# A change to a kernel

A Trainium2 kernel in raw Bass. Each change is traced through the code before it is run; then its result is given, and at the end why.

## The inputs

From the reference program:

~~~python
kernel_name = 'mk_gnn_preln_d2_gnn_r8_da5cb5'
_drawn_inputs = setup_inputs
def setup_inputs(seed: int=0):
    np.random.seed(seed)
    _w = jnp.asarray
    def _rec_inputs():
        import jax
        import jax.numpy as jnp
        _gk = jax.random.key(seed)
        x = -0.0001006 + 1 * jax.random.normal(jax.random.fold_in(_gk, 1), (6250, 96), jnp.float32)
        src = jax.random.randint(jax.random.fold_in(_gk, 2), (100000,), 0, 6250, jnp.int32)
        dst = jnp.minimum((6250 * jax.random.uniform(jax.random.fold_in(_gk, 3), (100000,)) ** 2.0).astype(jnp.int32), 49999)
        _o = jnp.argsort(dst, stable=True)
        src = src[_o]
        dst = dst[_o]
        return (x, src, dst)
    x, src, dst = _rec_inputs()
    def _L0_gnn_setup():
        import jax, jax.numpy as jnp
        import numpy as np
        N_NODES = 6250
        N_EDGES = 100000
        IN_FEATS = 96
        OUT_FEATS = 96
        EPS = 1e-08
        key = jax.random.key(seed)
        k1, k2, k3, k4, k5 = jax.random.split(key, 5)
        feat = jax.random.normal(k1, (N_NODES, IN_FEATS), dtype=jnp.float32)
        src = jax.random.randint(k2, (N_EDGES,), 0, N_NODES, dtype=jnp.int32)
        dst = jax.random.randint(k3, (N_EDGES,), 0, N_NODES, dtype=jnp.int32)
        edge_index = jnp.stack([src, dst], axis=0)
        gain = float(np.sqrt(2.0))
        bound = gain * float(np.sqrt(6.0 / (IN_FEATS + OUT_FEATS)))
        W_self = jax.random.uniform(k4, (OUT_FEATS, IN_FEATS), minval=-bound, maxval=bound, dtype=jnp.float32)
        W_neigh = jax.random.uniform(k5, (OUT_FEATS, IN_FEATS), minval=-bound, maxval=bound, dtype=jnp.float32)
        return {'feat': feat, 'edge_index': edge_index, 'W_self': W_self, 'W_neigh': W_neigh}
    _L0_gnn_all = _L0_gnn_setup()
    _L0_gnn_in = {k: v for k, v in _L0_gnn_all.items() if k in ('W_self', 'W_neigh')}
    del _L0_gnn_all
    def _L1_gnn_setup():
        import jax, jax.numpy as jnp
        import numpy as np
        N_NODES = 6250
        N_EDGES = 100000
        D_MODEL = 96
        HEADS = 4
        key = jax.random.key(seed)
        ks = jax.random.split(key, 6)
        scale = 1.0 / np.sqrt(D_MODEL)
        return {'embeds': jax.random.normal(ks[0], (N_NODES, D_MODEL), dtype=jnp.float32), 'qW': jax.random.normal(ks[1], (D_MODEL, D_MODEL), dtype=jnp.float32) * scale, 'kW': jax.random.normal(ks[2], (D_MODEL, D_MODEL), dtype=jnp.float32) * scale, 'vW': jax.random.normal(ks[3], (D_MODEL, D_MODEL), dtype=jnp.float32) * scale, 'rows': jax.random.randint(ks[4], (N_EDGES,), 0, N_NODES, dtype=jnp.int32), 'cols': jax.random.randint(ks[5], (N_EDGES,), 0, N_NODES, dtype=jnp.int32)}
    _L1_gnn_all = _L1_gnn_setup()
    _L1_gnn_in = {k: v for k, v in _L1_gnn_all.items() if k in ('qW', 'kW', 'vW')}
    del _L1_gnn_all
    return {'x': x, 'src': src, 'dst': dst, 'L0_gnn_W_self': _L0_gnn_in['W_self'], 'L0_gnn_W_neigh': _L0_gnn_in['W_neigh'], 'L1_gnn_qW': _L1_gnn_in['qW'], 'L1_gnn_kW': _L1_gnn_in['kW'], 'L1_gnn_vW': _L1_gnn_in['vW']}
def setup_inputs(seed=0):
    import zlib
    import numpy as np
    out = dict(_drawn_inputs(seed))
    spreads = {}
    factors = {}
    for name, (base, spread) in spreads.items():
        noise = np.random.default_rng([zlib.crc32(name.encode()), seed]).standard_normal(out[name].shape)
        drawn = base * np.exp(spread * noise) if base else spread * noise
        out[name] = jnp.asarray(drawn.astype(out[name].dtype))
    for name, factor in factors.items():
        out[name] = (out[name] * factor).astype(out[name].dtype)
    return out
~~~

## The kernel

This version passes the check below. Parts that the changes do not touch are left out, as marked.

~~~python
import concourse.bass as bass
from concourse import mybir
from contextlib import ExitStack
P = 128
N_NODES = 6250
N_EDGES = 100000
D = 96
HEADS = 4
DH = D // HEADS
EPS_LN = 1e-5
EPS = 1e-8
NB = -(-N_NODES // P)
NPAD = NB * P
TAIL = N_NODES - (NB - 1) * P
BLK = -(-(-(-N_EDGES // P)) // P)
GT = 4
RAWT = -(-(-(-N_EDGES // P)) // GT) * GT
RAW_GROUPS = RAWT // GT
RING = 4
# ... lines 20 to 34 left out
assert A_GROUPS % RING == B_GROUPS % RING == C_GROUPS % RING == 0 and COLS <= BLK * P
W0 = D + 1
SPLIT = 3 * D + 2
MID, LOW = D + 1, 2 * D + 1
# ... lines 39 to 44 stand in the diff
    def __init__(self, name, sem, key, other, unit_shift, units, lists, unit_bucket):
        self.key, self.other = key, other
        self.unit_shift, self.units, self.tiles = unit_shift, units, (units << unit_shift) // P
# ... lines 48 to 64 left out
def gnn_program(nc, x, src, dst, w_self, w_neigh, qw, kw, vw, h_table, kv_table, out):
# ... lines 66 to 68 left out
    X = mybir.AxisListType.X
    with ExitStack() as ctx:
        def sb(name, shape, dt):
            return ctx.enter_context(nc.sbuf_tensor(name, shape, dt))
        def sem(name):
            return ctx.enter_context(nc.semaphore(name))
# ... lines 75 to 79 left out
        ident = sb("ident", [P, P], f32)
        before = sb("before", [P, P], f32)
# ... lines 82 to 84 left out
        eps_col = sb("eps_col", [P, 1], f32)
        w_rows = sb("w_rows", [D, 2, D], f32)
        w_in = sb("w_in", [D, 2, D], f32)
        w_qkv = sb("w_qkv", [D, 3 * D], f32)
# ... lines 89 to 111 left out
        xs = sb("xs", [P, NB, D], f32)
        h = sb("h", [P, NB, D], f32)
        work = sb("work", [P, NB, D], f32)
        parts = sb("parts", [P, NB, SPLIT], bf16)
        stat = sb("stat", [P, NB], f32)
        stat2 = sb("stat2", [P, NB], f32)
        acc = sb("acc", [P, NB + 1, W1], f32)
        rec = sb("rec", [P, NB, HEADS], f32)
# ... lines 120 to 122 left out
        hot = sb("hot", [P, RING, GT, P], f32)
        hot_t = sb("hot_t", [P, 2, GT, P], bf16)
        prod = sb("prod", [P, GT, D], f32)
        score = sb("score", [P, 2, GT * HEADS], f32)
        weighted = sb("weighted", [P, 2, GT, W1], f32)
        node_t = sb("node_t", [D, 2, NT7, P], f32)
        flat = lambda t: t.rearrange("p a f -> p (a f)")
        flat3 = lambda t: t.rearrange("p a b f -> p (a b f)")
        raw = flat3(hot[:, :, :, :])[:, 0:2 * BLK * P].bitcast(i32).rearrange("p (k b e) -> p k b e", k=2, b=BLK)
        raw_f = flat3(msg[:, :, :, :])[:, 0:2 * BLK * P].rearrange("p (k b e) -> p k b e", k=2, b=BLK)
# ... lines 133 to 139 stand in the diff
        ints = flat(work[:, :, :])[:, 4 * CPAD:4 * CPAD + TILES0].bitcast(i32)
        bucket = flat(work[:, :, :])[:, 4 * CPAD + TILES0:4 * CPAD + TILES0 + COLS // 2].bitcast(f16)
        past_end = hot_tile[:, 0, 0, :]
        g_span = units_f[0:BLK, 0:1]
        psA = ctx.enter_context(nc.psum_tensor("psA", [P, 2 * HALF], f32))
        psB = ctx.enter_context(nc.psum_tensor("psB", [P, 2 * HALF], f32))
        psC = ctx.enter_context(nc.psum_tensor("psC", [P, 2 * HALF], f32))
        psD = ctx.enter_context(nc.psum_tensor("psD", [P, 2 * HALF], f32))
        BK0 = Bucketing("bk0", sem, edge_dst, edge_src, 9, GROUPS0, (idx0, local0), window[:, 0, :])
        BK1 = Bucketing("bk1", sem, edge_src, edge_dst, 7, TILES1, (idx1, local1), bucket1[:, :])
# ... lines 150 to 156 stand in the diff
        s_dve = sem("s_dve")
        s_raw_f = sem("s_raw_f")
        s_edge_t = sem("s_edge_t")
# ... lines 160 to 170 stand in the diff
        s_tile_ends_t = sem("s_tile_ends_t")
        s_windows = sem("s_windows")
# ... lines 173 to 178 left out
        s_gathered0 = [sem(f"s_gathered0_{i}") for i in range(RING)]
        s_gathered1 = [sem(f"s_gathered1_{i}") for i in range(RING)]
# ... lines 181 to 194 stand in the diff
        s_hot_t = sem("s_hot_t")
        s_hot_t_in = sem("s_hot_t_in")
# ... lines 197 to 202 left out
        s_out_ready = sem("s_out_ready")
        s_out = sem("s_out")
        block = ctx.enter_context(nc.Block())
        def wait(eng, semaphore, value):
            if not isinstance(value, int) or value > 0:
                eng.wait_ge(semaphore, value)
# ... lines 209 to 219 left out
        def unpack(eng, regs, packed):
            for g, reg in enumerate(regs):
                if g:
                    eng.reg_alu(reg, packed, 6 * g, ALU.logical_shift_right)
# ... lines 224 to 263 stand in the diff
            nc.gpsimd.iota(iota_i, [[1, TILES0]], base=0, channel_multiplier=0).then_inc(s_iota, 1)
            goal = pool.alloc_register("staged_goal")
            def gather(staged, gathered, lo, hi, table, rows):
                with pool.Fori(lo // RING, hi // RING):
                    for u in range(RING):
                        pool.wait_ge(staged, goal)
                        pool.reg_add(goal, goal, 1)
                        for g in range(GT):
# ... lines 272 to 283 stand in the diff
            gather(s_staged1, s_gathered1, 0, GROUPS1, kv_table, msg)
# ... lines 285 to 295 stand in the diff
                act.wait_ge(b.cols_staged, m + 1)
                act.wait_ge(b.hot_rows, m + 1)
                act.wait_ge(b.scattered, m + 1)
                for c in range(CC):
                    for part in range(2):
                        last = nc.scalar.mul(code_row[:, slot % 2, c, part, :], hot_row[:, slot % 2, c, :],
                                             cols_stage[:, slot, c, 2 + part:3 + part])
                last.then_inc(b.code_rows, 1)
# ... lines 304 to 307 left out
            def code_steps(b, m, slot):
                code_chunk(b, m, slot)
                copy(cols_stage[:, (slot + 2) % 4, :, :], cols[:, bass.ds(m * CC + 2 * CC, CC), :]).then_inc(b.cols_staged, 1)
            def stage_lists(idx, local, n, u, staged):
                copy(loc_stage[:, u, :], local[:, bass.ds(n * GT, GT)])
                copy(idx_stage[:, u, :], idx[:, bass.ds(n * GT, GT)]).then_inc(staged, 1)
# ... lines 314 to 322 stand in the diff
                with act.Fori(0, CHUNKS // 4) as i:
                    for c in range(4):
# ... lines 325 to 338 left out
                    restage0(n, u)
            with act.If_ne(r, 0):
# ... lines 341 to 363 stand in the diff
            def hot_t_out(n, u):
                act.wait_ge(s_hot_t, n + 1)
                wait(act, s_q_edge, n - 1)
                copy(hot_t[:, u % 2, :, :], bank(psA, u % 2).rearrange("p (g e) -> p g e", g=GT)).then_inc(s_hot_t_in, 1)
            def attend_step(n, u):
                act.wait_ge(s_clipped, n + 1)
                wait(act, s_summed1, n - 1)
# ... lines 371 to 379 left out
        def _(dve):
            V = nc.vector
            chain = [0]
            def link(ins, semaphore=s_dve, count=chain):
# ... lines 384 to 391 stand in the diff
            V.memset(eps_col[:, :], EPS_LN)
            V.memset(parts[:, :, D:MID], 1.0)
            V.memset(parts[:, :, SPLIT - 1:SPLIT], 0.0)
# ... lines 395 to 402 left out
            link(V.tensor_copy(iota_f[:, :], iota_i[:, 0:P]))
            V.tensor_copy(iota_b[:, :], iota_i[:, 0:2 * P])
# ... lines 405 to 430 stand in the diff
            dsts = raw_f[:, 1, :, :]
            tile_ends = base[:, 0:2 * BLK].rearrange("p (k b) -> p k b", k=2)
            filled = scan[:, 0:BLK * P].rearrange("p (b e) -> p b e", b=BLK)
            V.tensor_reduce(tile_ends[:, 0, :], dsts, X, ALU.max)
            link(V.tensor_scalar(filled, dsts, 0.0, float(2 * NPAD), ALU.is_lt, ALU.mult))
            link(V.tensor_tensor(filled, filled, dsts, ALU.add))
            V.tensor_reduce(tile_ends[:, 1, :], filled, X, ALU.min).then_inc(s_tile_ends, 1)
            for k, (e, ps) in enumerate(((edge_src, psB), (edge_dst, psC))):
                dve.wait_ge(s_edge_t, k + 1)
                V.tensor_copy(e[:, :], ps[:, 0:BLK * P]).then_inc(s_edge, 1)
            dve.wait_ge(s_w_t, 1)
            V.tensor_copy(w_in[:, :, :], psD[0:D, HALF:HALF + 2 * D].rearrange("p (w f) -> p w f", w=2)).then_inc(s_w_ready, 1)
            dve.wait_ge(s_tile_ends_t, 1)
            G = P // GT
            g_max, g_min = position[0:BLK, 0:G], position[0:BLK, G:2 * G]
            gi_max, gi_min = ints[0:BLK, G:2 * G], ints[0:BLK, 0:G]
            V.tensor_reduce(g_max, psD[0:BLK, 0:P].rearrange("p (g t) -> p g t", t=GT), X, ALU.max)
            link(V.tensor_reduce(g_min, psD[0:BLK, P:2 * P].rearrange("p (g t) -> p g t", t=GT), X, ALU.min))
            V.tensor_copy(gi_max, g_max)
            link(V.tensor_copy(gi_min, g_min))
            V.tensor_scalar(gi_max, gi_max, 7, None, ALU.arith_shift_right)
            link(V.tensor_scalar(gi_min, gi_min, 7, None, ALU.arith_shift_right))
            link(V.tensor_scalar(gi_min, gi_min, NB - 1.0, None, ALU.min))
            link(V.tensor_tensor(g_max, gi_max, gi_min, ALU.subtract))
            V.tensor_scalar(gi_max, g_max, 0.0, None, ALU.is_gt).then_inc(s_windows, 1)
            link(V.tensor_reduce(g_min[:, 0:1], g_max, X, ALU.max))
            V.tensor_scalar(g_span, g_min[:, 0:1], 1.0, None, ALU.is_gt).then_inc(s_windows, 1)
            dve.wait_ge(s_window_all, 1)
            V.tensor_scalar(slow[:, :], psD[0:1, HALF:HALF + 1], 1.0, None, ALU.mult).then_inc(s_wide, 1)
            dve.wait_ge(s_window_row, 32)
            V.tensor_copy(scan[0:1, 0:BLK * G], window[0:1, 0, 0:BLK * G]).then_inc(s_window_f, 1)
            V.scalar_tensor_tensor(window[0:1, 0, 0:BLK * G], window[0:1, 1, 0:BLK * G], float(NEXT), window[0:1, 0, 0:BLK * G], ALU.mult, ALU.add)
            V.tensor_scalar(idx0[:, 0:RAWT], edge_src[:, 0:RAWT], 0.0, None, ALU.max)
            dve.wait_ge(s_window_all, 2)
            V.scalar_tensor_tensor(
# ... lines 466 to 471 stand in the diff
                do(V.tensor_copy(wi, keys))
                do(V.tensor_scalar(wi, wi, 7, None, ALU.arith_shift_right))
# ... lines 474 to 477 left out
                do(V.scalar_tensor_tensor(w, position[:, :], -1024.0, others, ALU.mult, ALU.add))
                do(V.tensor_scalar(cols[:, 0:COLS, 3], w, 1.0 / 1024.0, None, ALU.mult))
                do(V.scalar_tensor_tensor(w, bucket[:, :], -float(P), keys, ALU.mult, ALU.add))
                do(V.tensor_scalar(w, w, 1.0, 8.0, ALU.add, ALU.mult))
                do(V.tensor_tensor(cols[:, 0:COLS, 2], w, position[:, :], ALU.add))
                do(V.memset(position[:, :], 0.0))
            def count_bucket(b, k, do):
                do(V.tensor_scalar(mask[:, :], bucket[:, :], iota_f[:, bass.ds(k, 1)], None, ALU.is_equal, ALU.add,
                                   accum_out=counts[:, bass.ds(k, 1)]))
            def bucket_starts(b, do):
# ... lines 488 to 492 left out
                V.tensor_tensor_scan(units_end[:, :], ones[:, 0:NB], units_f[:, :], 0.0, ALU.mult, ALU.add).then_inc(b.units_end, 1)
# ... lines 494 to 516 left out
            def hot_chunk(b, m, slot):
                dve.wait_ge(b.cols_staged, m + 1)
                dve.wait_ge(b.scattered, m + 1)
                for c in range(CC):
                    last = V.tensor_scalar(hot_row[:, slot % 2, c, :], iota_h[:, 0:P], cols_stage[:, slot, c, 0:1], None, ALU.is_equal)
                last.then_inc(b.hot_rows, 1)
                for c in range(CC):
                    last = V.tensor_scalar(hot_tile[:, slot % 2, c, 0:b.tiles], iota_h[:, 0:b.tiles], cols_stage[:, slot, c, 1:2], None, ALU.is_equal)
                last.then_inc(b.hot_tiles, 1)
            def decode(b, do):
                code = scan[:, 0:b.tiles].bitcast(i32)
                wi = ints[:, 0:b.tiles]
                dve.wait_ge(b.code, 1)
                dve.wait_ge(b.cols_staged, CHUNKS + 2)
                do(V.tensor_scalar(code, psA[:, 0:b.tiles], 1024.0, None, ALU.mult))
                do(V.tensor_scalar(wi, code, 13, None, ALU.arith_shift_right))
                V.tensor_scalar(b.other_idx[:, 0:b.tiles], code, 8191, None, ALU.bitwise_and)
                V.tensor_scalar(b.local[:, 0:b.tiles], wi, -1.0, None, ALU.add).then_inc(b.lists, 1)
            r = is_slow(dve, "dve_slow")
            dve.wait_ge(s_lists0, 1)
            with dve.If_ne(r, 0):
                chain0 = [0]
                do = lambda ins: link(ins, BK0.step, chain0)
                codes(BK0, do)
# ... lines 541 to 595 left out
            V.memset(acc[:, 0:half, :], 0.0).then_inc(s_added0, 1)
            V.memset(acc[:, half:, :], 0.0).then_inc(s_added0, 1)
# ... lines 598 to 609 left out
            link(V.scalar_tensor_tensor(packed, tiles_of[:, :, 3], float(NEXT), tiles_of[:, :, 2], ALU.mult, ALU.add))
            link(V.scalar_tensor_tensor(packed, packed, float(NEXT), tiles_of[:, :, 1], ALU.mult, ALU.add))
            link(V.scalar_tensor_tensor(packed, packed, float(NEXT), tiles_of[:, :, 0], ALU.mult, ALU.add))
            place_bucket(BK1, 0, link)
            group_steps(A, B, lambda n, u: place_bucket(BK1, n - (A - 1), link), 4)
            rows_and_tiles(BK1, link)
# ... lines 616 to 623 left out
            decode(BK1, link)
# ... lines 625 to 656 stand in the diff
                if g == 0:
                    dve.wait_ge(s_staged1, n + 1)
                ins = V.tensor_scalar(hot[:, u % RING, g, :], iota_f[:, :], loc_stage[:, u % RING, g:g + 1], None, ALU.is_equal)
                if g == GT - 1:
                    ins.then_inc(s_hot1, 1)
            def add1_tile(n, u, g):
                b = dve.snap(tile_regs[g], min_val=0, max_val=NB - 1)
                sums = flat(acc[:, bass.ds(b, 1), :])
                if g == 0:
                    dve.wait_ge(s_summed1, n + 1)
                wait(dve, s_added1, n * GT + g)
                V.tensor_tensor(sums, sums, bank(psC, u % 2)[:, g * W1:(g + 1) * W1], ALU.add).then_inc(s_added1, 1)
# ... lines 669 to 673 left out
            def attend_step(n, u):
# ... lines 675 to 677 left out
                link(V.tensor_tensor(prod[:, :, :], bank(psB, u % 2)[:, 0:GT * D].rearrange("p (g f) -> p g f", g=GT),
                                     msg[:, u, :, 0:D], ALU.mult))
                link(V.tensor_reduce(score[:, u % 2, :], prod[:, :, :].rearrange("p g (h d) -> p (g h) d", d=DH), X, ALU.add))
# ... lines 681 to 686 left out
                wait(dve, s_summed1, n - 1)
                V.tensor_tensor(weighted[:, u % 2, :, 0:D].rearrange("p g (h d) -> p g h d", h=HEADS),
                                msg[:, u, :, D:2 * D].rearrange("p g (h d) -> p g h d", h=HEADS),
                                weighted[:, u % 2, :, D:W1].unsqueeze(3).to_broadcast([P, GT, HEADS, DH]),
                                ALU.mult).then_inc(s_weighted, 1)
# ... lines 692 to 698 stand in the diff
                hot1_tile(1, 1, g)
# ... lines 700 to 708 left out
                add1_tile(GROUPS1 - 1, RING - 1, g)
# ... lines 710 to 720 stand in the diff
            T = nc.tensor.transpose
            pe.wait_ge(s_const, 1)
            pe.wait_ge(s_w_in, 80)
            for k in range(2):
                last = T(psD[0:D, HALF + k * D:HALF + (k + 1) * D], w_rows[:, k, :], ident[0:D, 0:D])
            last.then_inc(s_w_t, 1)
            pe.wait_ge(s_raw_f, 1)
            for k, ps in ((0, psB), (1, psC)):
                for b in range(BLK):
                    last = T(ps[:, b * P:(b + 1) * P], raw_f[:, k, b, :], ident[:, :])
                last.then_inc(s_edge_t, 1)
            pe.wait_ge(s_tile_ends, 1)
            for k in range(2):
                last = T(psD[0:BLK, k * P:(k + 1) * P], base[:, k * BLK:(k + 1) * BLK], ident[:, :])
            last.then_inc(s_tile_ends_t, 1)
            pe.wait_ge(s_w_ready, 1)
            pe.wait_ge(s_windows, 2)
            mm(psD[0:1, HALF:HALF + 1], ones[0:BLK, 0:1], g_span, start=True, stop=True).then_inc(s_window_all, 1)
            pe.wait_ge(s_window_f, 1)
            mm(psD[:, 0:BLK * P // GT], ones[0:1, :], scan[0:1, 0:BLK * P // GT], start=True, stop=True).then_inc(s_window_all, 1)
            def bucket_totals(b):
                pe.wait_ge(b.counts, 1)
                mm(psD[:, 0:NB], before[:, :], counts[:, :], start=True, stop=True)
                mm(psD[:, NB:2 * NB], ones[:, :], counts[:, :], start=True, stop=True).then_inc(b.totals, 1)
                pe.wait_ge(b.units_end, 1)
                mm(psD[0:NB, HALF:HALF + 1], units_end[0:1, :], ones[0:1, 0:1], start=True, stop=True).then_inc(b.end_t, 1)
                pe.wait_ge(b.past_end, 1)
                for lo, hi in halves(b.units):
                    last = mm(psC[0:1, lo:hi], ones_h[0:NB, :], past_end[0:NB, lo:hi], start=True, stop=True)
                last.then_inc(b.unit_bucket_sum, 1)
            def start_scatter(b):
                for lo, hi in halves(b.tiles):
                    mm(psA[:, lo:hi], zeros_h[:, :], iota_h[:, lo:hi], start=True, stop=False).then_inc(b.scattered, 1)
            def scatter_chunk(b, m, slot):
                pe.wait_ge(b.hot_tiles, m + 1)
                pe.wait_ge(b.code_rows, m + 1)
                for c in range(CC):
                    for part in range(2):
                        for lo, hi in halves(b.tiles):
                            last = mm(psA[:, lo:hi], code_row[:, slot % 2, c, part, :], hot_tile[:, slot % 2, c, lo:hi],
                                      start=False, stop=False)
                last.then_inc(b.scattered, 1)
            def end_scatter(b):
                for lo, hi in halves(b.tiles):
                    last = mm(psA[:, lo:hi], zeros_h[:, :], iota_h[:, lo:hi], start=False, stop=True)
                last.then_inc(b.code, 1)
# ... lines 767 to 777 left out
            def sum0_half(n, u, half):
                o = bank(psB, u % 2)[:, half * P:half * P + W0]
                for g in range(GT):
                    for k, (lo, hi) in enumerate(((0, W0), (MID, MID + D), (LOW, LOW + D))):
                        last = mm(o[:, 0:hi - lo], hot0[:, u, g, half * P:(half + 1) * P], msg0[:, u, g, lo:hi],
# ... lines 783 to 807 left out
            with pe.If_ne(r, 0):
                with pe.Fori(C // RING, GROUPS0 // RING) as i:
# ... lines 810 to 841 stand in the diff
                pe.reg_load(q_packed, packed1[0:1, bass.ds(n, 1)])
                unpack(pe, q_regs, q_packed)
            def transpose_hot(n, u):
                pe.wait_ge(s_hot1, n + 1)
                wait(pe, s_hot_t_in, n - 1)
                for g in range(GT):
                    last = T(bank(psA, u % 2)[:, g * P:(g + 1) * P], hot[:, u % RING, g, :], ident[:, :])
                last.then_inc(s_hot_t, 1)
            def q_of_edges(n, u):
                pe.wait_ge(s_hot_t_in, n + 1)
                wait(pe, s_clipped, n - 1)
                for g in range(GT):
                    b = pe.snap(q_regs[g], min_val=0, max_val=NB - 1)
                    for k in range(3):
                        last = mm(bank(psB, u % 2)[:, g * D:(g + 1) * D], hot_t[:, u % 2, g, :],
                                  flat(parts[:, bass.ds(b, 1), k * D:(k + 1) * D]), start=(k == 0), stop=(k == 2))
                last.then_inc(s_q_edge, 1)
            def sum_weighted(n, u):
                pe.wait_ge(s_weighted, n + 1)
                wait(pe, s_added1, (n - 1) * GT)
                for g in range(GT):
                    last = mm(bank(psC, u % 2)[:, g * W1:(g + 1) * W1], hot[:, u, g, :], weighted[:, u % 2, g, :], start=True, stop=True)
# ... lines 864 to 870 stand in the diff
            def attend_step(n, u):
# ... lines 872 to 876 left out
def kernel(x, src, dst, L0_gnn_W_self, L0_gnn_W_neigh, L1_gnn_qW, L1_gnn_kW, L1_gnn_vW):
# ... lines 878 to 887 left out
    h_table = nc.dram_tensor("h_table", (NPAD, SPLIT), mybir.dt.bfloat16, kind="Internal").ap()
    kv_table = nc.dram_tensor("kv_table", (NPAD, 2 * D), mybir.dt.float32, kind="Internal").ap()
# ... lines 890 to 893 left out
~~~

## The check

Each version is built for the chip and then run in the instruction-level simulator with its race detector on. The run must end, and the outputs must be finite and agree with the reference within bounds. A version can fail by a data race, a semaphore race, a deadlock, NaN or inf, wrong values, a read of memory that it has not written, or a refusal by the build. The simulator fills memory that was never written with NaN and refuses most reads of bytes that still belong to an earlier tile. The race detector takes semaphore waits and drains, with what follows from them, as order. Queue order serves between TensorE's matmuls and transposes, except in the row-tile case below; on another engine it does not order a compute instruction's write after an earlier compute instruction's read, whatever the distance. It also counts as data races, when nothing orders them, two engines on one PSUM bank and 32-partition quadrant, reads included; two matmuls from different row tiles of one tiling mode into one bank and quadrant; and two Pool instructions in which different Q7 cores both read or both write the same 16 partitions, the cores being counted from each operand's start partition. A wait on an engine's compute instruction covers its earlier compute instructions. Most reads of SBUF or PSUM bytes last written under another tensor's name are refused, padding included.

## Change 1, to the kernel above

~~~diff
--- before.py
+++ after.py
@@ -39,6 +39,7 @@
 W1 = D + HEADS
 NT7 = 7
 STEPS7 = NB // NT7
+LOADS = ((0, 2), (2, 5), (5, STEPS7))
 HALF = 512
 assert NB <= NEXT and GT * 6 <= 24 and NB % NT7 == 0 and max(TILES0, TILES1) <= 2 * HALF
 class Bucketing:
@@ -133,7 +134,7 @@
         iota_i = flat3(msg[:, :, :, :])[:, 2 * BLK * P:2 * BLK * P + TILES0].bitcast(i32)
         msg0 = flat3(msg[:, :, :, :])[:, 0:RING * GT * SPLIT // 2].bitcast(bf16).rearrange("p (r g f) -> p r g f", r=RING, g=GT)
         hot0 = flat3(hot[:, :, :, :]).bitcast(bf16).rearrange("p (r g e) -> p r g e", r=RING, g=GT)
-        node_stage = flat3(hot[:, :, :, :])[:, 0:2 * NT7 * D].rearrange("p (k t f) -> p k t f", k=2, t=NT7)
+        mean_t = flat3(hot[:, :, :, :])[0:D, 0:2 * NT7 * P].rearrange("p (k t e) -> p k t e", k=2, t=NT7)
         kv_stage = flat3(msg[:, :, :, :])[:, 0:4 * NT7 * D].rearrange("p (k t f) -> p k t f", k=2, t=NT7)
         CPAD = COLS + 2 * CC
         cols = flat(work[:, :, :])[:, 0:4 * CPAD].rearrange("p (t c) -> p t c", c=4)
@@ -150,7 +151,7 @@
         s_raw_set = sem("s_raw_set")
         s_edges_in = sem("s_edges_in")
         s_x_set = sem("s_x_set")
-        s_x_in = sem("s_x_in")
+        s_x_in = [sem(f"s_x_in{i}") for i in range(len(LOADS))]
         s_w_in = sem("s_w_in")
         s_iota = sem("s_iota")
         s_const = sem("s_const")
@@ -160,11 +161,16 @@
         s_edge = sem("s_edge")
         s_w_t = sem("s_w_t")
         s_w_ready = sem("s_w_ready")
+        s_row_sum = sem("s_row_sum")
         s_centred = sem("s_centred")
         s_squared = sem("s_squared")
         s_var = sem("s_var")
         s_sd = sem("s_sd")
+        s_rstd = sem("s_rstd")
         s_h = sem("s_h")
+        s_high = sem("s_high")
+        s_rest = sem("s_rest")
+        s_mid = sem("s_mid")
         s_parts = sem("s_parts")
         s_h_table = sem("s_h_table")
         s_tile_ends = sem("s_tile_ends")
@@ -181,14 +187,16 @@
         s_hot0 = sem("s_hot0")
         s_summed0 = sem("s_summed0")
         s_added0 = sem("s_added0")
-        s_neigh = sem("s_neigh")
-        s_node_staged = sem("s_node_staged")
+        s_mean = sem("s_mean")
         s_node_t = sem("s_node_t")
         s_node_t_in = sem("s_node_t_in")
         s_dense = sem("s_dense")
         s_x1 = sem("s_x1")
-        s_kv = sem("s_kv")
-        s_q = sem("s_q")
+        s_q_made = sem("s_q_made")
+        s_kv_made = sem("s_kv_made")
+        s_kv_low = sem("s_kv_low")
+        s_kv_high = sem("s_kv_high")
+        s_residual = sem("s_residual")
         s_kv_table = [sem(f"s_kv_table{i}") for i in range(2)]
         s_staged1 = sem("s_staged1")
         s_hot1 = sem("s_hot1")
@@ -224,40 +232,59 @@
                 eng.reg_alu(reg, reg if g else packed, NEXT - 1, ALU.bitwise_and)
         bank = lambda ps, k: ps[:, k * HALF:(k + 1) * HALF]
         halves = lambda n: ((0, HALF), (HALF, n)) if n > HALF else ((0, n),)
+        tiles_of_step = lambda i: slice(i * NT7, (i + 1) * NT7)
         PER = HALF // D
         A, B, C = A_GROUPS, A_GROUPS + B_GROUPS, RAW_GROUPS
         @block.sync
         def _(sp):
+            by_tile = lambda t: t.rearrange("(t p) f -> p t f", p=P)
+            def rows_of(a, b, each):
+                whole = min(b * NT7, NB - 1)
+                each(slice(a * NT7 * P, whole * P), slice(a * NT7, whole))
+                if b == STEPS7:
+                    each(slice(whole * P, N_NODES), None)
             full = (BLK - 1) * P * P
             rows = (N_EDGES - full) // P
             rest = N_EDGES - full - rows * P
-            sp.wait_ge(s_x_set, 1)
-            sp.dma_start(xs[:, 0:NB - 1, :], x[0:(NB - 1) * P, :].rearrange("(t p) f -> p t f", p=P)).then_inc(s_x_in, 16)
-            sp.dma_start(xs[0:TAIL, NB - 1, :], x[(NB - 1) * P:N_NODES, :]).then_inc(s_x_in, 16)
             sp.wait_ge(s_raw_set, 1)
             for k, e in enumerate((src, dst)):
                 sp.dma_start(raw[:, k, 0:BLK - 1, :], e[0:full].rearrange("(b p e) -> p b e", p=P, e=P)).then_inc(s_edges_in, 16)
                 sp.dma_start(raw[0:rows, k, BLK - 1, :], e[full:full + rows * P].rearrange("(p e) -> p e", e=P)).then_inc(s_edges_in, 16)
                 sp.dma_start(raw[rows:rows + 1, k, BLK - 1, 0:rest], e[full + rows * P:N_EDGES].rearrange("(p e) -> p e", p=1)).then_inc(s_edges_in, 16)
+            sp.wait_ge(s_x_set, 1)
+            for c, (a, b) in enumerate(LOADS):
+                def load(rows, tiles):
+                    if tiles:
+                        sp.dma_start(xs[:, tiles, :], by_tile(x[rows, :])).then_inc(s_x_in[c], 16)
+                    else:
+                        sp.dma_start(xs[0:TAIL, NB - 1, :], x[rows, :]).then_inc(s_x_in[c], 16)
+                rows_of(a, b, load)
             sp.dma_start(w_rows[:, 0, :], w_self).then_inc(s_w_in, 16)
             sp.dma_start(w_rows[:, 1, :], w_neigh).then_inc(s_w_in, 16)
             for k, w in enumerate((qw, kw, vw)):
                 sp.dma_start(w_qkv[:, k * D:(k + 1) * D], w).then_inc(s_w_in, 16)
-            sp.wait_ge(s_parts, 1)
-            sp.dma_start(h_table.rearrange("(t p) f -> p t f", p=P), parts[:, :, :]).then_inc(s_h_table, 16)
             sp.wait_ge(s_windows, 1)
             for k in range(2):
                 sp.dma_start(window[0:1, k, 0:BLK * P // GT], ints[0:BLK, k * P // GT:(k + 1) * P // GT]).then_inc(s_window_row, 16)
-            for i in range(STEPS7):
-                sp.wait_ge(s_kv, i + 1)
-                sp.dma_start(kv_table[i * NT7 * P:(i + 1) * NT7 * P, :].rearrange("(t p) f -> p t f", p=P), kv_stage[:, i % 2, :, :]).then_inc(s_kv_table[i % 2], 16)
-            sp.wait_ge(s_out_ready, 1)
-            sp.dma_start(out[0:(NB - 1) * P, :].rearrange("(t p) f -> p t f", p=P), work[:, 0:NB - 1, :]).then_inc(s_out, 16)
-            sp.dma_start(out[(NB - 1) * P:N_NODES, :], work[0:TAIL, NB - 1, :]).then_inc(s_out, 16)
-            sp.wait_ge(s_h_table, 16)
+            for a, b in LOADS:
+                sp.wait_ge(s_parts, b)
+                sp.dma_start(by_tile(h_table[a * NT7 * P:b * NT7 * P, :]), parts[:, a * NT7:b * NT7, :]).then_inc(s_h_table, 16)
+            for i in range(STEPS7):
+                sp.wait_ge(s_kv_low, i + 1)
+                sp.wait_ge(s_kv_high, i + 1)
+                sp.dma_start(by_tile(kv_table[i * NT7 * P:(i + 1) * NT7 * P, :]), kv_stage[:, i % 2, :, :]).then_inc(s_kv_table[i % 2], 16)
+            for i in range(STEPS7):
+                sp.wait_ge(s_out_ready, i + 1)
+                def store(rows, tiles):
+                    if tiles:
+                        sp.dma_start(by_tile(out[rows, :]), work[:, tiles, :]).then_inc(s_out, 16)
+                    else:
+                        sp.dma_start(out[rows, :], work[0:TAIL, NB - 1, :]).then_inc(s_out, 16)
+                rows_of(i, i + 1, store)
+            sp.wait_ge(s_h_table, 16 * len(LOADS))
             for j in range(2):
                 sp.wait_ge(s_kv_table[j], 16 * len(range(j, STEPS7, 2)))
-            sp.wait_ge(s_out, 32)
+            sp.wait_ge(s_out, 16 * (STEPS7 + 1))
         @block.gpsimd
         def _(pool):
             nc.gpsimd.iota(iota_part_i[:, :], [[0, 1]], base=0, channel_multiplier=1).then_inc(s_iota, 1)
@@ -272,12 +299,25 @@
                             nc.gpsimd.indirect_dma_start(
                                 rows[:, u, g, :], None, table,
                                 bass.IndirectOffsetOnAxis(ap=idx_stage[:, u, g:g + 1], axis=0)).then_inc(gathered[u], 16)
-            pool.wait_ge(s_h_table, 16)
+            def low_part(k, i, low):
+                t = tiles_of_step(i)
+                pool.wait_ge(s_mid, k * STEPS7 + i + 1)
+                nc.gpsimd.tensor_tensor(parts[:, t, low:low + D], work[:, t, :], parts[:, t, low - D:low], ALU.subtract).then_inc(s_parts, 1)
+            for i in range(STEPS7):
+                low_part(0, i, LOW)
+            pool.wait_ge(s_h_table, 16 * len(LOADS))
             pool.reg_mov(goal, 1)
             gather(s_staged0, s_gathered0, 0, RAW_GROUPS, h_table, msg0)
             r = is_slow(pool, "pool_slow")
             with pool.If_ne(r, 0):
                 gather(s_staged0, s_gathered0, RAW_GROUPS, GROUPS0, h_table, msg0)
+            for i in range(STEPS7):
+                t = tiles_of_step(i)
+                pool.wait_ge(s_h, STEPS7 + i + 1)
+                nc.gpsimd.tensor_tensor(xs[:, t, :], xs[:, t, :], h[:, t, :], ALU.add).then_inc(s_residual, 1)
+                if i:
+                    low_part(1, i - 1, 2 * D)
+            low_part(1, STEPS7 - 1, 2 * D)
             for j in range(2):
                 pool.wait_ge(s_kv_table[j], 16 * len(range(j, STEPS7, 2)))
             pool.reg_mov(goal, 1)
@@ -285,11 +325,15 @@
         @block.scalar
         def _(act):
             copy = nc.scalar.copy
-            def layer_norm_part(k):
-                act.wait_ge(s_centred, k + 1)
-                nc.scalar.activation(h[:, :, :], work[:, :, :], ACT.Square).then_inc(s_squared, 1)
-                act.wait_ge(s_var, k + 1)
-                nc.scalar.activation(stat2[:, :], stat[:, :], ACT.Sqrt, bias=eps_col[:, :], scale=1.0 / D).then_inc(s_sd, 1)
+            def square(k, i):
+                act.wait_ge(s_centred, k * STEPS7 + i + 1)
+                nc.scalar.activation(h[:, tiles_of_step(i), :], work[:, tiles_of_step(i), :], ACT.Square).then_inc(s_squared, 1)
+            def deviation(k):
+                act.wait_ge(s_var, (k + 1) * STEPS7)
+                nc.scalar.activation(stat[:, :], stat2[:, :], ACT.Sqrt, bias=eps_col[:, :], scale=1.0 / D).then_inc(s_sd, 1)
+            def mid_part(k, i, mid):
+                act.wait_ge(s_rest, k * STEPS7 + i + 1)
+                copy(parts[:, tiles_of_step(i), mid:mid + D], work[:, tiles_of_step(i), :]).then_inc(s_mid, 1)
             def stage_cols(b, m, slot):
                 copy(cols_stage[:, slot, :, :], cols[:, bass.ds(m * CC, CC), :]).then_inc(b.cols_staged, 1)
             def code_chunk(b, m, slot):
@@ -314,9 +358,16 @@
             def restage0(n, u):
                 act.wait_ge(s_summed0, n + 1)
                 stage_lists(idx0, local0, n + RING, u, s_staged0)
-            act.wait_ge(s_x_in, 32)
             act.wait_ge(s_const, 1)
-            layer_norm_part(0)
+            for i in range(STEPS7):
+                square(0, i)
+            deviation(0)
+            for i in range(STEPS7):
+                act.wait_ge(s_h, i + 1)
+                copy(parts[:, tiles_of_step(i), 0:D], h[:, tiles_of_step(i), :]).then_inc(s_high, 1)
+                if i:
+                    mid_part(0, i - 1, MID)
+            mid_part(0, STEPS7 - 1, MID)
             r = is_slow(act, "act_slow")
             with act.If_ne(r, 0):
                 start_codes(BK0)
@@ -341,23 +392,35 @@
                 with act.Fori(C // RING, GROUPS0 // RING) as i:
                     for u in range(RING):
                         restage0(i * RING + u, u)
-            act.wait_ge(s_neigh, 1)
-            for i in range(STEPS7):
-                wait(act, s_node_t, i)
-                copy(node_stage[:, 0, :, :], h[:, i * NT7:(i + 1) * NT7, :])
-                copy(node_stage[:, 1, :, :], work[:, i * NT7:(i + 1) * NT7, :]).then_inc(s_node_staged, 1)
-                act.wait_ge(s_node_t, i + 1)
-                wait(act, s_dense, i)
-                copy(node_t[:, 0, :, :], psA[0:D, 0:NT7 * P].rearrange("p (t e) -> p t e", t=NT7)).then_inc(s_node_t_in, 1)
-            act.wait_ge(s_x1, STEPS7)
-            layer_norm_part(1)
-            act.wait_ge(s_h, 2)
-            for i in range(STEPS7):
-                wait(act, s_node_t, STEPS7 + i)
-                copy(node_stage[:, 0, :, :], h[:, i * NT7:(i + 1) * NT7, :]).then_inc(s_node_staged, 1)
+            transposed = lambda ps: ps[0:D, 0:NT7 * P].rearrange("p (t e) -> p t e", t=NT7)
+            for i in range(STEPS7 + 2):
+                if i < STEPS7:
+                    act.wait_ge(s_node_t, i + 1)
+                    wait(act, s_dense, i - 1)
+                    copy(node_t[:, i % 2, :, :], transposed(psA))
+                    copy(mean_t[:, i % 2, :, :], transposed(psB)).then_inc(s_node_t_in, 1)
+                if i >= 2:
+                    square(1, i - 2)
+            deviation(1)
+            def h1_t_out(i):
                 act.wait_ge(s_node_t, STEPS7 + i + 1)
-                wait(act, s_dense, STEPS7 + i)
-                copy(node_t[:, 0, :, :], psA[0:D, 0:NT7 * P].rearrange("p (t e) -> p t e", t=NT7)).then_inc(s_node_t_in, 1)
+                wait(act, s_kv_made, i - 1)
+                copy(node_t[:, i % 2, :, :], transposed(psA)).then_inc(s_node_t_in, 1)
+            h1_t_out(0)
+            for i in range(STEPS7):
+                if i + 1 < STEPS7:
+                    h1_t_out(i + 1)
+                act.wait_ge(s_q_made, i + 1)
+                for k, (a, b) in enumerate(((0, PER), (PER, NT7))):
+                    last = copy(parts[:, i * NT7 + a:i * NT7 + b, 0:D], bank(psB, k)[:, 0:(b - a) * D].rearrange("p (t f) -> p t f", f=D))
+                last.then_inc(s_high, 1)
+                act.wait_ge(s_kv_made, i + 1)
+                if i >= 2:
+                    act.wait_ge(s_kv_table[i % 2], 16 * (i // 2))
+                for k in range(2):
+                    last = copy(kv_stage[:, i % 2, 2 * k:2 * k + 2, :], bank(psC, k)[:, 0:4 * D].rearrange("p (t f) -> p t f", f=2 * D))
+                last.then_inc(s_kv_low, 1)
+                mid_part(1, i, D)
             act.wait_ge(BK1.lists, 1)
             for n in range(RING):
                 stage_lists(idx1, local1, n, n, s_staged1)
@@ -384,8 +447,8 @@
                 count[0] = count[0] + 1
                 ins.then_inc(semaphore, 1)
                 dve.wait_ge(semaphore, count[0])
+            V.memset(raw[:, :, BLK - 1, :], -1).then_inc(s_raw_set, 1)
             V.memset(xs[:, NB - 1, :], 0.0).then_inc(s_x_set, 1)
-            V.memset(raw[:, :, BLK - 1, :], -1).then_inc(s_raw_set, 1)
             V.memset(ones[:, :], 1.0)
             V.memset(ones_h[:, :], 1.0)
             V.memset(zeros_h[:, :], 0.0)
@@ -405,26 +468,24 @@
             V.tensor_copy(iota_h[:, :], iota_i[:, :])
             V.tensor_scalar(before[:, :], iota_f[:, :], iota_part[:, :], None, ALU.is_gt)
             V.tensor_scalar(ident[:, :], iota_f[:, :], iota_part[:, :], None, ALU.is_equal).then_inc(s_const, 1)
-            bc = lambda ap, n: ap.unsqueeze(2).to_broadcast([P, NB, n])
-            def layer_norm(k, source):
-                link(V.tensor_reduce(stat[:, :], source[:, :, :], X, ALU.add))
-                link(V.tensor_scalar(stat[:, :], stat[:, :], 1.0 / D, None, ALU.mult))
-                V.tensor_tensor(work[:, :, :], source[:, :, :], bc(stat[:, :], D), ALU.subtract).then_inc(s_centred, 1)
-                dve.wait_ge(s_squared, k + 1)
-                V.tensor_reduce(stat[:, :], h[:, :, :], X, ALU.add).then_inc(s_var, 1)
+            over = lambda ap: ap.unsqueeze(2).to_broadcast([P, NT7, D])
+            def row_sum(k, i):
+                V.tensor_reduce(stat[:, tiles_of_step(i)], xs[:, tiles_of_step(i), :], X, ALU.add).then_inc(s_row_sum, 1)
+            def centre(k, i):
+                t = tiles_of_step(i)
+                dve.wait_ge(s_row_sum, k * STEPS7 + i + 1)
+                V.scalar_tensor_tensor(work[:, t, :], over(stat[:, t]), -1.0 / D, xs[:, t, :], ALU.mult, ALU.add).then_inc(s_centred, 1)
+            def variance(k, i):
+                t = tiles_of_step(i)
+                dve.wait_ge(s_squared, k * STEPS7 + i + 1)
+                V.tensor_reduce(stat2[:, t], h[:, t, :], X, ALU.add).then_inc(s_var, 1)
+            def inverse_deviation(k):
                 dve.wait_ge(s_sd, k + 1)
-                link(V.reciprocal(stat[:, :], stat2[:, :]))
-                link(V.tensor_tensor(work[:, :, :], work[:, :, :], bc(stat[:, :], D), ALU.mult))
-                V.tensor_scalar(h[:, :, :], work[:, :, :], 0.0, None, ALU.max).then_inc(s_h, 1)
-                dve.wait_ge(s_h, k + 1)
-            def split(source, mid, low):
-                link(V.tensor_copy(parts[:, :, 0:D], source[:, :, :]))
-                link(V.tensor_tensor(work[:, :, :], source[:, :, :], parts[:, :, 0:D], ALU.subtract))
-                link(V.tensor_copy(parts[:, :, mid:mid + D], work[:, :, :]))
-                return V.tensor_tensor(parts[:, :, low:low + D], work[:, :, :], parts[:, :, mid:mid + D], ALU.subtract)
-            dve.wait_ge(s_x_in, 32)
-            layer_norm(0, xs)
-            split(h, MID, LOW).then_inc(s_parts, 1)
+                V.reciprocal(stat2[:, :], stat[:, :]).then_inc(s_rstd, 1)
+                dve.wait_ge(s_rstd, k + 1)
+            def normalise(i):
+                t = tiles_of_step(i)
+                V.scalar_tensor_tensor(h[:, t, :], work[:, t, :], 0.0, over(stat2[:, t]), ALU.max, ALU.mult).then_inc(s_h, 1)
             dve.wait_ge(s_edges_in, 96)
             V.tensor_copy(raw_f, raw).then_inc(s_raw_f, 1)
             dve.wait_ge(s_raw_f, 1)
@@ -466,6 +527,24 @@
                 local0[:, 0:RAWT].rearrange("p (g t) -> p g t", t=GT),
                 psD[:, 0:RAW_GROUPS].unsqueeze(2).to_broadcast([P, RAW_GROUPS, GT]), -float(P),
                 edge_dst[:, 0:RAWT].rearrange("p (g t) -> p g t", t=GT), ALU.mult, ALU.add).then_inc(s_lists0, 1)
+            for i in range(STEPS7 + 3):
+                for c, (a, b) in enumerate(LOADS):
+                    if i == a:
+                        dve.wait_ge(s_x_in[c], 32 if b == STEPS7 else 16)
+                if i < STEPS7:
+                    row_sum(0, i)
+                if 1 <= i <= STEPS7:
+                    centre(0, i - 1)
+                if i >= 3:
+                    variance(0, i - 3)
+            inverse_deviation(0)
+            normalise(0)
+            for i in range(STEPS7):
+                if i + 1 < STEPS7:
+                    normalise(i + 1)
+                t = tiles_of_step(i)
+                dve.wait_ge(s_high, i + 1)
+                V.tensor_tensor(work[:, t, :], h[:, t, :], parts[:, t, 0:D], ALU.subtract).then_inc(s_rest, 1)
             def codes(b, do):
                 keys, others = b.key[:, 0:COLS], b.other[:, 0:COLS]
                 w, wi = scan[:, 0:COLS], ints[:, 0:COLS]
@@ -625,32 +704,45 @@
             dve.wait_ge(BK1.lists, 1)
             deg = acc[:, 0:NB, D:W0].rearrange("p t o -> p (t o)")
             link(V.tensor_scalar(stat[:, :], deg, EPS, None, ALU.add))
-            link(V.reciprocal(stat[:, :], stat[:, :]))
-            link(V.tensor_scalar(work[:, :, :], acc[:, 0:NB, 0:D], EPS, None, ALU.add))
-            V.tensor_tensor(work[:, :, :], work[:, :, :], bc(stat[:, :], D), ALU.mult).then_inc(s_neigh, 1)
-            for i in range(STEPS7):
-                dve.wait_ge(s_node_t, i + 1)
-                wait(dve, s_dense, i)
-                V.tensor_copy(node_t[:, 1, :, :], psB[0:D, 0:NT7 * P].rearrange("p (t e) -> p t e", t=NT7)).then_inc(s_node_t_in, 1)
+            link(V.reciprocal(stat2[:, :], stat[:, :]))
+            def mean(i):
+                t = tiles_of_step(i)
+                V.scalar_tensor_tensor(work[:, t, :], acc[:, t, 0:D], EPS, over(stat2[:, t]), ALU.add, ALU.mult).then_inc(s_mean, 1)
+            def add_x1(i):
                 dve.wait_ge(s_dense, i + 1)
                 for k, (a, b) in enumerate(((0, PER), (PER, NT7))):
                     xt = xs[:, i * NT7 + a:i * NT7 + b, :]
-                    last = V.tensor_tensor(xt, xt, bank(psC, k)[:, 0:(b - a) * D].rearrange("p (t f) -> p t f", f=D), ALU.add)
+                    last = V.tensor_tensor(xt, xt, bank((psC, psD)[i % 2], k)[:, 0:(b - a) * D].rearrange("p (t f) -> p t f", f=D), ALU.add)
                 last.then_inc(s_x1, 1)
-            dve.wait_ge(s_x1, STEPS7)
-            layer_norm(1, xs)
-            for i in range(STEPS7):
-                dve.wait_ge(s_dense, STEPS7 + i + 1)
+            for i in range(STEPS7):
+                mean(i)
+            for i in range(STEPS7 + 3):
+                if i < STEPS7:
+                    add_x1(i)
+                if 1 <= i <= STEPS7:
+                    centre(1, i - 1)
+                if i < STEPS7:
+                    dve.wait_ge(s_x1, i + 1)
+                    row_sum(1, i)
+                if i >= 3:
+                    variance(1, i - 3)
+            inverse_deviation(1)
+            normalise(0)
+            for i in range(STEPS7):
+                if i + 1 < STEPS7:
+                    normalise(i + 1)
+                dve.wait_ge(s_high, STEPS7 + i + 1)
+                for k, (a, b) in enumerate(((0, PER), (PER, NT7))):
+                    t = slice(i * NT7 + a, i * NT7 + b)
+                    last = V.tensor_tensor(work[:, t, :], bank(psB, k)[:, 0:(b - a) * D].rearrange("p (t f) -> p t f", f=D), parts[:, t, 0:D], ALU.subtract)
+                last.then_inc(s_rest, 1)
+                dve.wait_ge(s_kv_made, i + 1)
                 if i >= 2:
                     dve.wait_ge(s_kv_table[i % 2], 16 * (i // 2))
-                for k, (a, b) in enumerate(((0, PER), (PER, NT7))):
-                    V.tensor_copy(work[:, i * NT7 + a:i * NT7 + b, :], bank(psB, k)[:, 0:(b - a) * D].rearrange("p (t f) -> p t f", f=D))
-                for k in range(4):
-                    a, b = 2 * k, min(2 * k + 2, NT7)
-                    last = V.tensor_copy(kv_stage[:, i % 2, a:b, :], bank(psC if k < 2 else psD, k % 2)[:, 0:(b - a) * 2 * D].rearrange("p (t f) -> p t f", f=2 * D))
-                last.then_inc(s_kv, 1)
-            dve.wait_ge(s_kv, STEPS7)
-            split(work, D, 2 * D).then_inc(s_q, 1)
+                for k in range(2):
+                    a, b = 2 * k + 4, min(2 * k + 6, NT7)
+                    last = V.tensor_copy(kv_stage[:, i % 2, a:b, :], bank(psD, k)[:, 0:(b - a) * 2 * D].rearrange("p (t f) -> p t f", f=2 * D))
+                last.then_inc(s_kv_high, 1)
             link(V.memset(acc[:, :, :], 0.0))
             tile_regs = [dve.alloc_register(f"tile_bucket{g}") for g in range(GT)]
             def hot1_tile(n, u, g):
@@ -692,7 +784,8 @@
                 load_buckets(n)
             def arrived(n, u):
                 return (n - u) * (16 * GT // RING) + 16 * GT
-            dve.wait_ge(s_q, 1)
+            dve.wait_ge(s_kv_high, STEPS7)
+            dve.wait_ge(s_kv_low, STEPS7)
             for g in range(GT):
                 hot1_tile(0, 0, g)
             for g in range(GT):
@@ -710,11 +803,16 @@
             dve.wait_ge(s_added1, TILES1)
             link(V.tensor_scalar(rec[:, :, :], acc[:, 0:NB, D:W1], EPS, None, ALU.add))
             link(V.reciprocal(rec[:, :, :], rec[:, :, :]))
-            V.tensor_tensor(xs[:, :, :], xs[:, :, :], h[:, :, :], ALU.add)
-            link(V.tensor_tensor(work[:, :, :].rearrange("p t (h d) -> p t h d", h=HEADS),
-                                 acc[:, 0:NB, 0:D].rearrange("p t (h d) -> p t h d", h=HEADS),
-                                 rec[:, :, :].unsqueeze(3).to_broadcast([P, NB, HEADS, DH]), ALU.mult))
-            V.tensor_tensor(work[:, :, :], work[:, :, :], xs[:, :, :], ALU.add).then_inc(s_out_ready, 1)
+            dve.wait_ge(s_residual, STEPS7)
+            by_head = lambda t: t.rearrange("p t (h d) -> p t h d", h=HEADS)
+            def scale_sums(i):
+                t = tiles_of_step(i)
+                link(V.tensor_tensor(by_head(work[:, t, :]), by_head(acc[:, t, 0:D]),
+                                     rec[:, t, :].unsqueeze(3).to_broadcast([P, NT7, HEADS, DH]), ALU.mult))
+            for i in range(STEPS7):
+                scale_sums(i)
+                t = tiles_of_step(i)
+                V.tensor_tensor(work[:, t, :], work[:, t, :], xs[:, t, :], ALU.add).then_inc(s_out_ready, 1)
         @block.tensor
         def _(pe):
             mm = nc.tensor.matmul
@@ -810,32 +908,45 @@
                     for u in range(RING):
                         sum_group0(i * RING + u, u)
             pe.wait_ge(BK1.lists, 1)
-            for i in range(STEPS7):
-                pe.wait_ge(s_node_staged, i + 1)
-                wait(pe, s_node_t_in, 2 * i)
-                for k, ps in ((0, psA), (1, psB)):
+            def transpose_h_mean(i):
+                pe.wait_ge(s_mean, i + 1)
+                wait(pe, s_node_t_in, i)
+                for source, ps in ((h, psA), (work, psB)):
                     for t in range(NT7):
-                        last = T(ps[0:D, t * P:(t + 1) * P], node_stage[:, k, t, :], ident[:, :])
+                        last = T(ps[0:D, t * P:(t + 1) * P], source[:, i * NT7 + t, :], ident[:, :])
                 last.then_inc(s_node_t, 1)
-                pe.wait_ge(s_node_t_in, 2 * (i + 1))
-                wait(pe, s_x1, i)
+            transpose_h_mean(0)
+            for i in range(STEPS7):
+                if i + 1 < STEPS7:
+                    transpose_h_mean(i + 1)
+                pe.wait_ge(s_node_t_in, i + 1)
+                wait(pe, s_x1, i - 1)
                 for t in range(NT7):
-                    o = bank(psC, t // PER)[:, (t % PER) * D:(t % PER + 1) * D]
-                    mm(o, node_t[:, 0, t, :], w_in[:, 0, :], start=True, stop=False)
-                    last = mm(o, node_t[:, 1, t, :], w_in[:, 1, :], start=False, stop=True)
+                    o = bank((psC, psD)[i % 2], t // PER)[:, (t % PER) * D:(t % PER + 1) * D]
+                    mm(o, node_t[:, i % 2, t, :], w_in[:, 0, :], start=True, stop=False)
+                    last = mm(o, mean_t[:, i % 2, t, :], w_in[:, 1, :], start=False, stop=True)
                 last.then_inc(s_dense, 1)
-            for i in range(STEPS7):
-                pe.wait_ge(s_node_staged, STEPS7 + i + 1)
+            def transpose_h1(i):
+                pe.wait_ge(s_h, STEPS7 + i + 1)
+                pe.wait_ge(s_node_t_in, STEPS7 + i)
                 for t in range(NT7):
-                    last = T(psA[0:D, t * P:(t + 1) * P], node_stage[:, 0, t, :], ident[:, :])
+                    last = T(psA[0:D, t * P:(t + 1) * P], h[:, i * NT7 + t, :], ident[:, :])
                 last.then_inc(s_node_t, 1)
-                pe.wait_ge(s_node_t_in, 2 * STEPS7 + i + 1)
-                wait(pe, s_kv, i)
+            transpose_h1(0)
+            for i in range(STEPS7):
+                if i + 1 < STEPS7:
+                    transpose_h1(i + 1)
+                pe.wait_ge(s_node_t_in, STEPS7 + i + 1)
+                pe.wait_ge(s_rest, STEPS7 + i)
                 for t in range(NT7):
-                    mm(bank(psB, t // PER)[:, (t % PER) * D:(t % PER + 1) * D], node_t[:, 0, t, :], w_qkv[:, 0:D], start=True, stop=True)
-                    last = mm(bank(psC if t < 4 else psD, t // 2 % 2)[:, (t % 2) * 2 * D:(t % 2 + 1) * 2 * D], node_t[:, 0, t, :],
+                    last = mm(bank(psB, t // PER)[:, (t % PER) * D:(t % PER + 1) * D], node_t[:, i % 2, t, :], w_qkv[:, 0:D], start=True, stop=True)
+                last.then_inc(s_q_made, 1)
+                wait(pe, s_kv_low, i)
+                wait(pe, s_kv_high, i)
+                for t in range(NT7):
+                    last = mm(bank(psC if t < 4 else psD, t // 2 % 2)[:, (t % 2) * 2 * D:(t % 2 + 1) * 2 * D], node_t[:, i % 2, t, :],
                               w_qkv[:, D:3 * D], start=True, stop=True)
-                last.then_inc(s_dense, 1)
+                last.then_inc(s_kv_made, 1)
             q_packed = pe.alloc_register("q_packed")
             q_regs = [pe.alloc_register(f"q_bucket{g}") for g in range(GT)]
             def load_q_buckets(n):
@@ -864,7 +975,7 @@
                 last.then_inc(s_summed1, 1)
             transpose_hot(0, 0)
             transpose_hot(1, 1)
-            pe.wait_ge(s_q, 1)
+            pe.wait_ge(s_parts, 2 * STEPS7)
             load_q_buckets(0)
             q_of_edges(0, 0)
             load_q_buckets(1)
~~~

### Trace

1. Hunks in order.
   - LOADS = (0,2),(2,5),(5,7). node_stage becomes mean_t in hot. s_x_in is split in three, and new semaphores appear.
   - SP: raw loads come first, then x in pieces; h_table in three pieces; kv on s_kv_low and s_kv_high; out per step.
   - Pool: `low_part` reads work and writes parts; a residual add goes into xs.
   - ACT: square, deviation, high and mid parts, transposed copies, and kv_stage from psC.
   - DVE: memsets swapped, first layer norm moved behind the window work, per-step chains, per-step output.
   - PE: transposes straight from h and work, psC/psD alternating, separate q and kv counts.

2. Do the load counts fit? `rows_of(5,7)` has whole = 48, so it issues two DMAs and the count is 32. The others issue one each, 16. DVE waits 16, 16 and 32. Output: seven steps plus the tail give 8 DMAs, and the last wait is 16*8. h_table: three DMAs, wait 48. SP takes `s_parts` at 2, 5 and 7. The counts fit.

3. Do the slices of parts fit? With k=0, high is 0:96, mid 97:193, low 193:289, and Pool reads low-D = 97. With k=1, mid is 96:192 and low 192:288. Pool operands are SBUF and start at partition 0. No fault.

4. Does the moved layer norm hit ints, which lies in work, under the window DMA? DVE passes `dve.wait_ge(s_window_row, 32)` before `centre` writes work, and SP had waited s_windows before reading. That wait closes both the read and the earlier write.

5. First norm by hand. centre(0,0) waits s_row_sum 1, square waits s_centred 1, and variance(0,0) runs at i=3 after s_squared 1. ACT deviation waits s_var 7 and DVE waits s_sd 1, so normalise writing h follows every variance read. stat is read by centre and then rewritten by ACT only after s_var 7, which is later in DVE order. The last step, i=6, behaves the same way.

6. Second layer, h and work. transpose_h_mean(i) reads h and work after s_mean i+1, and its results are used before s_dense i+1. add_x1(i) waits that, centre(1,i) then overwrites work, and square(1,i) overwrites h after s_centred 8+i. Ordered for i=0, 3 and 6.

7. PSUM in that loop. psA and psB at i+1 wait s_node_t_in i+1. Dense i goes to psC or psD and waits s_x1 i-1, which covers add_x1(i-2) of the same pair. node_t slot i%2 waits s_dense i-1, and so does mean_t. mean_t covers 1792 of hot's 2048 floats; hot1_tile writes come only after s_kv_high and s_kv_low 7. Clean.

8. Does the offset loop deadlock? ACT at i=2 copies and then waits s_centred 8. DVE centre(1,0) comes at its i=1 after s_dense 2. PE needs s_node_t_in 2, given by ACT i=1. DVE at i=3 waits s_squared 8, given at ACT i=2. Progress holds. In the q/kv loop, h1_t_out(i+1) needs normalise(i+1), which DVE issues before its s_high wait, and s_kv_made i, which needs only low and high i-1.

9. q/kv banks. PE q at i waits s_rest 7+i. DVE's rest follows ACT's high through s_high, so psB is read by one engine at a time and is free for the next write. kv: ACT reads psC, DVE reads psD, and PE waits both. kv_stage slots wait 16*(i//2) for i>=2, and the next increment cannot occur before these writes. Closed.

10. Residual: Pool adds into xs after s_h 8+i, past all centre reads. DVE waits s_residual 7. low_part(1,6) follows the residuals, so that wait does not cover it. PE waits s_parts 14 before q_of_edges.

11. Who may still read work once the first norm ends on DVE? Before, the subtract making the low part ran on DVE itself. Now DVE's last line is `V.tensor_tensor(work[:, t, :], h..., parts...).then_inc(s_rest, 1)`. After it ACT runs mid_part(0,6) reading work, then s_mid 7, then Pool `nc.gpsimd.tensor_tensor(parts[...], work[:, t, :], ...)`, then s_parts 7. Next on DVE stand only `dve.wait_ge(s_lists0, 1)`, its own earlier increment, and `codes`, whose first write is `V.tensor_copy(wi, keys)` with wi = ints in work.

12. Which bytes collide? work has 49*96 = 4704 floats per partition, 672 per step. cols starts at 0. About 782 edge columns at four floats exceed 3100, so ints starts past float 3100, in step 4, and runs through step 5. bucket lies behind it. Pool's low_part for steps 4 to 6 reads exactly there. DVE waited only s_high 7, which precedes ACT's mid_part(0,5) and (0,6); no printed DVE wait names s_mid or s_parts.

13. Does the executed path reach such a write? codes(BK0) sits under `If_ne(r, 0)`. Sorted dst with at least about 8 edges per node gives groups of 512 edges about 64 nodes wide, so a span above 1 is unlikely and this branch is probably skipped. BK1 is bucketed on every path, since place_bucket(BK1, 0) and decode(BK1) are unconditional, so its codes write ints, bucket and cols in work too. The place of that call is in left-out lines.

14. Could a hidden wait order it? A wait on s_staged0 would cover ACT's reads, since staging follows mid_part. Pool's reads would be covered through s_gathered0 or PE's s_summed0, after the first group. Codes for BK1 must precede its counting, and counting precedes the steps from A on, so the call most naturally stands before the first group. The acc memset before it adds no Pool order. The old s_parts came from DVE itself, so unchanged lines had no cause to wait for it there.

15. Weighing: counts, banks and the second layer close. What remains is DVE writing ints and cols in work against Pool's low_part reads, and ACT's if no staging wait comes first, with no printed order. Forecast: a data race on work after the first split. The doubt is the unseen place of BK1's codes.

Verdict before the run: it fails with a data race (chance of passing: 36 in 100).

### Result

The version failed with a data race.

~~~text
RaceCondition: Single-core race (core 0)
WRITE(work) without proper synchronization with prior op READ(work) which is Pool instruction #12, but this WRITE is only synchronized with Pool instructions through #7.
Prior Instruction I-131 :  PL TensorTensor wait:S[s_mid]>=5 out=[dt.bfloat16@parts_set+8313:[[14210, 128], [290, 7], [1, 96]]] in=[dt.float32@work_set+2688:[[4704, 128], [1, 672]], dt.bfloat16@parts_set+8217:[[14210, 128], [290, 7], [1, 96]]] op=AluOpType.subtract  update:S[s_parts]++1
Current Instruction I-1492 : DVE TensorCopy out=[dt.int32@work_set+3192:[[4704, 128], [1, 792]]] in=[dt.float32@edge_src_set:[[896, 128], [1, 792]]]  update:S[s_dve]++1
~~~

## Trying a fix

Steps 11 and 12 found it: Pool #12, waiting `s_mid` 5, is `low_part(0, 4)`, reading `work` 2688–3359; I-1492, keyed on `edge_src`, is BK1's `wi` copy at 3192–3983. DVE needs `s_parts` 7 before any `codes`, which also covers ACT's reads and BK0's branch.

~~~diff
--- before.py
+++ after.py
@@ -546,4 +546,5 @@
                 dve.wait_ge(s_high, i + 1)
                 V.tensor_tensor(work[:, t, :], h[:, t, :], parts[:, t, 0:D], ALU.subtract).then_inc(s_rest, 1)
+            dve.wait_ge(s_parts, STEPS7)
             def codes(b, do):
                 keys, others = b.key[:, 0:COLS], b.other[:, 0:COLS]
~~~

Count 7 follows all first-layer `low_part` reads, and each waited for ACT's `s_mid`, so both engines are finished with `work`. DVE has already given `s_rest` 7, and Pool's and ACT's first-layer loops need nothing later from DVE, so no cycle arises. Increment 8 comes from Pool after the counted seven. The second layer's reads reach DVE through PE's `s_parts` 14. The left-out lines could still hold another fault. Chance of passing: 85 in 100.

The patched version passed the check.

The pass confirms the count and that no cycle arises; the patched version was not run on a chip. The added wait cures the fault. Standing before the branch, it holds back all DVE work after it until Pool's seventh low part, on either path, and so gives up any overlap of that work with the low parts. The whole change remains, and the final rewrite of `work` needed no further wait.

## Why change 1 failed

The deciding rule is the detector's and that of the Trainium skill's architecture page: engines run unsynchronised unless a semaphore stands between them. In the earlier kernel `split` ran wholly on DVE. Its linked waits covered its `work` reads except the last, which DVE's next wait on its own later copy, `dve.wait_ge(s_raw_f, 1)`, covered. A chip could compute low parts from the bits of those integers (not run).

The trace in hindsight. The forecast was right, and steps 11, 12 and 14 decided it. Step 8 is false where it says that s_kv_made i "needs only low and high i-1": it also needs s_node_t_in STEPS7+i and s_rest STEPS7+i-1, both given without a cycle. Step 12's estimate of about 782 columns is 792 in the message. Step 11's "only" passes over `r = is_slow(dve, "dve_slow")`, whose body is left out. Step 13 guessed that the BK0 branch is skipped, which fits the message, since it names BK1's copy and not BK0's earlier one, and step 14 guessed the place of BK1's codes, which is left out. The message settles that it was BK1's write and that no hidden wait ordered that Pool read before it.

To carry over. When part of a computation moves from one engine to another, list every later write to the buffers that the moved part reads, and every later access to those that it writes, views such as `ints` and `cols` included, and in PSUM also every other engine's later access to the same bank and 32-partition quadrant, reads included; then find what orders each after the moved part, for example a wait on the new engine's semaphore, or a chain of waits through other engines.
